# A change to a kernel

A Trainium2 kernel in raw Bass. Each change is traced through the code before it is run; then its result is given, and at the end why.

## The inputs

The reference program's inputs, by name, type and shape:

~~~text
x: float32 [8, 512, 512]
ctx_1024: float32 [8, 512, 512]
g_xattn: float32 [1]
g_ffn: float32 [1]
L0_xattn_Wq: float32 [1024, 512]
L0_xattn_bq: float32 [1024]
L0_xattn_Wk: float32 [1024, 512]
L0_xattn_bk: float32 [1024]
L0_xattn_Wv: float32 [1024, 512]
L0_xattn_bv: float32 [1024]
L0_xattn_Wo: float32 [512, 1024]
L0_ffn_w1: float32 [2048, 512]
L0_ffn_conv_w: float32 [2048, 1, 3]
L0_ffn_conv_b: float32 [2048]
L0_ffn_w2: float32 [512, 2048]
~~~

## The kernel

This version passes the check below.

~~~python
from contextlib import ExitStack
import concourse.bass as bass
from concourse import mybir
P = 128
ALU = mybir.AluOpType
ACT = mybir.ActivationFunctionType
F32 = mybir.dt.float32
F32R = mybir.dt.float32r
BF16 = mybir.dt.bfloat16
AX_X = mybir.AxisListType.X
NB, S, D = 8, 512, 512
H, DK = 16, 64
HD = H * DK
F = 2048
DC = D // P
TC = S // P
NP = H // 2
FC = F // P
LN_EPS = 1e-5
QUANT_EPS = 1e-5
ROUND = 1.5 * 2.0**23
UNITS = 2 * H
TASKS = []
for _p in range(NP):
    TASKS.append((4 * _p, 1, "K", (_p + 1) % NP, (_p + 1) // NP))
    TASKS.append((4 * _p + 1, 1, "Q", (_p + 1) % NP, (_p + 1) // NP))
    TASKS.append((4 * _p + 3, 1, "V", (_p + 2) % NP, (_p + 2) // NP))
TASKS += [(26, 0, "X", 0, 1), (26, 1, "X", 1, 1), (27, 0, "X", 2, 1), (28, 0, "X", 3, 1)]
TASKS.sort(key=lambda t: t[:2])
FIRST_TASKS = [t for t in TASKS if t[4] == 1]
NFIRST, NTASKS = len(FIRST_TASKS), len(TASKS)
class Batch:
    def __init__(self, b, first=False, last=False):
        self.b, self.first, self.last = b, first, last
    def upto(self, per_batch, n):
        return self.b * per_batch + n
def wait(eng, sem, value):
    if isinstance(value, int) and value <= 0:
        return
    eng.wait_ge(sem, value)
def wait_apart(eng, sem, value):
    eng.wait_ge(sem, value)
    eng.nop(nofuse=True)
def over_batches(eng, body):
    body(Batch(0, first=True))
    with eng.Fori(1, NB - 1) as b:
        body(Batch(b))
    body(Batch(NB - 1, last=True))
def attention_pass(nc, x, ctx_t, wq_t, wk_t, wv_t, bq, bk, bv, ident_dram, context_dram):
    with ExitStack() as stack:
        def sb(name, shape, dt):
            return stack.enter_context(nc.sbuf_tensor(name, shape, dt))
        def sem(name):
            return stack.enter_context(nc.semaphore(name))
        scores = stack.enter_context(nc.psum_tensor("scores", [P, 2, 2, S], F32))
        turned = stack.enter_context(nc.psum_tensor("turned", [P, 2, TC, P], F32))
        proj = stack.enter_context(nc.psum_tensor("proj", [P, S], F32))
        out_acc = stack.enter_context(nc.psum_tensor("out_acc", [P, S], F32))
        weights = {}
        for name in ("v", "k", "q"):
            weights[name] = (sb(f"w{name}H", [P, DC, HD], F32R), sb(f"w{name}L", [P, DC, HD], F32R))
        xnH, xnL = sb("xnH", [P, DC, S], F32R), sb("xnL", [P, DC, S], F32R)
        ctH, ctL = sb("ctH", [P, DC, S], F32R), sb("ctL", [P, DC, S], F32R)
        x_sb = sb("x_sb", [P, TC, D], F32)
        ct_raw = sb("ct_raw", [P, 2, S], F32)
        qHL = sb("qHL", [P, 2, 2, S], F32R)
        kHH = sb("kHH", [P, 2, 2, S], F32R)
        kL = sb("kL", [P, 2, S], F32R)
        vHL = sb("vHL", [P, 2, TC, 4, 2, DK], F32R)
        probs = sb("probs", [P, 2, 2, S], F32)
        ptH, ptL = sb("ptH", [P, TC, S], F32R), sb("ptL", [P, TC, S], F32R)
        low_rows = sb("low_rows", [DK, S], F32)
        context = sb("context", [P, 2, S], F32)
        ident = sb("ident_sb", [P, P], F32)
        bq_sb, bk_sb, bq8 = sb("bq_sb", [P, NP], F32), sb("bk_sb", [P, NP], F32), sb("bq8", [P, NP], F32)
        bv_sb = sb("bv_sb", [DK, H], F32)
        stats, mean_var = sb("stats", [P, TC, 6], F32), sb("mean_var", [P, TC, 2], F32)
        var_eps, rstd, minus_half = sb("var_eps", [P, TC], F32), sb("rstd", [P, TC], F32), sb("minus_half", [P, TC], F32)
        neg_max, row_sum, inv_sum = sb("neg_max", [P, 2, 2], F32), sb("row_sum", [P, 2, 2], F32), sb("inv_sum", [P, 2, 2], F32)
        consts_in = sem("consts_in")
        half_set, bias_scaled = sem("half_set"), sem("bias_scaled")
        stage_in = [sem("stage_in0"), sem("stage_in1")]
        weight_high, weight_low = sem("weight_high"), sem("weight_low")
        x_in = sem("x_in")
        ct_in = [sem("ct_in0"), sem("ct_in1")]
        ct_high, ct_low = sem("ct_high"), sem("ct_low")
        stats_done, var_done, rstd_done, xn_done = sem("stats_done"), sem("var_done"), sem("rstd_done"), sem("xn_done")
        mean_done = sem("mean_done")
        task_done, task_high, task_low = sem("task_done"), sem("task_high"), sem("task_low")
        k_copied = [sem("k_copied0"), sem("k_copied1")]
        scores_done, max_done, exp_done = sem("scores_done"), sem("max_done"), sem("exp_done")
        inv_done, probs_done = sem("inv_done"), sem("probs_done")
        turned_done, pt_high, pt_low = sem("turned_done"), sem("pt_high"), sem("pt_low")
        pv_done, low_rows_done, context_done = sem("pv_done"), sem("low_rows_done"), sem("context_done")
        stored = [sem("stored0"), sem("stored1")]
        order = [(w, c) for w in ("v", "k", "q") for c in range(DC)]
        arrived = {"v": DC, "k": 2 * DC, "q": 3 * DC}
        w_dram = {"q": wq_t, "k": wk_t, "v": wv_t}
        w_scale = {"q": float(DK) ** -0.5, "k": 1.0, "v": 1.0}
        def task_count(bt, n):
            return bt.upto(NTASKS, NFIRST + n + 1)
        def tasks_of(bt, u, part):
            return [(n, t[2], t[3], t[4]) for n, t in enumerate(TASKS)
                    if t[0] == u and t[1] == part and not (bt.last and t[4])]
        def done_tasks(bt, kind, which):
            for n, t in enumerate(TASKS):
                if t[2:4] == (kind, which):
                    if t[4] == 0:
                        return task_count(bt, n)
                    if bt.first:
                        return FIRST_TASKS.index(t) + 1
                    return bt.upto(NTASKS, NFIRST + n + 1 - NTASKS)
        def pt_half(pt, u):
            half = u % 2
            return pt[:, :, half * 2 * P:(half + 1) * 2 * P].rearrange("p c (q k) -> p c q k", q=2)
        def v_part(which, part):
            t = 2 * (which % 2)
            return vHL[:, which // 2 % 2, t:t + 2, :, part, :]
        def free_v(eng, bt, which, ahead):
            if bt is not None:
                wait(eng, pv_done, bt.upto(H, ahead * H + 4 * (which // 2) - 4))
        def free_pair(eng, bt, which, ahead):
            if bt is not None:
                wait(eng, scores_done, bt.upto(UNITS, ahead * UNITS + 4 * (which - 1)))
        block = stack.enter_context(nc.Block())
        @block.sync
        def _(sp):
            sp.dma_start(x_sb[:], x[0].rearrange("(t p) d -> p t d", p=P)).then_inc(x_in, 16)
            sp.dma_start(ident[:], ident_dram).then_inc(consts_in, 16)
            sp.dma_start(bq_sb[:], bq).then_inc(consts_in, 16)
            sp.dma_start(bk_sb[:], bk).then_inc(consts_in, 16)
            sp.dma_start(bv_sb[:], bv).then_inc(consts_in, 16)
            for i, (w, c) in enumerate(order):
                wait(sp, weight_low, i - 1)
                stage = probs[:, i % 2].rearrange("p a s -> p (a s)")
                sp.dma_start(stage, w_dram[w][c * P:(c + 1) * P, :]).then_inc(stage_in[i % 2], 16)
                if i < 2:
                    sp.dma_start(ct_raw[:, i], ctx_t[0, i * P:(i + 1) * P, :]).then_inc(ct_in[i], 16)
            for c in (2, 3):
                wait(sp, ct_low, c - 1)
                sp.dma_start(ct_raw[:, c % 2], ctx_t[0, c * P:(c + 1) * P, :]).then_inc(ct_in[c % 2], 16)
            def copy_k(bt, count, pair, ahead):
                sp.wait_ge(task_high, count)
                a = pair % 2
                sp.dma_start(kHH[64:128, a, 0].bitcast(F32), kHH[0:64, a, 0].bitcast(F32)).then_inc(k_copied[a], 16)
                sp.dma_start(kHH[0:64, a, 1].bitcast(F32), kHH[64:128, a, 1].bitcast(F32)).then_inc(k_copied[a], 16)
            copy_k(None, [t[2] for t in FIRST_TASKS].index("K") + 1, 0, 0)
            def body(bt):
                for u in range(UNITS):
                    if not bt.last:
                        if u == 2:
                            sp.wait_ge(task_done, done_tasks(bt, "X", TC - 1))
                            sp.dma_start(x_sb[:], x[bt.b + 1].rearrange("(t p) d -> p t d", p=P)).then_inc(x_in, 16)
                        if u in (4, 5):
                            sp.wait_ge(ct_low, bt.upto(DC, u - 1))
                            sp.dma_start(ct_raw[:, u % 2], ctx_t[bt.b + 1, (u - 4) * P:(u - 3) * P, :]).then_inc(ct_in[u % 2], 16)
                        if u == 25:
                            for c in (2, 3):
                                sp.wait_ge(ct_low, bt.upto(DC, DC + c - 1))
                                sp.dma_start(ct_raw[:, c % 2], ctx_t[bt.b + 1, c * P:(c + 1) * P, :]).then_inc(ct_in[c % 2], 16)
                    for n, kind, which, ahead in tasks_of(bt, u, 0) + tasks_of(bt, u, 1):
                        if kind == "K":
                            copy_k(bt, task_count(bt, n), which, ahead)
                    if u % 4 == 1 and not (bt.first and u == 1):
                        store(bt, u // 4 - 1)
                if bt.last:
                    store(bt, NP - 1)
            def store(bt, pair):
                sp.wait_ge(context_done, bt.upto(H, 2 * pair + 2))
                row = bt.b * NP + pair
                sp.dma_start(context_dram[row], context[:, pair % 2]).then_inc(stored[pair % 2], 16)
            over_batches(sp, body)
            for a in range(2):
                sp.wait_ge(stored[a], 16 * NB * NP // 2)
        @block.gpsimd
        def _(pool):
            pool.memset(minus_half[:], -0.5).then_inc(half_set, 1)
            pool.wait_ge(half_set, 1)
            def inverse_deviation(n):
                pool.wait_ge(var_done, n + 1)
                pool.tensor_tensor(rstd[:], var_eps[:], minus_half[:], ALU.pow).then_inc(rstd_done, 1)
            def context_low(base, c):
                pool.wait_ge(ct_high, base + c + 1)
                pool.tensor_tensor(ctL[:, c], ct_raw[:, c % 2], ctH[:, c].bitcast(F32), ALU.subtract).then_inc(ct_low, 1)
            def normalise(bt, u):
                for q in range(2):
                    if q == 0:
                        wait_apart(pool, inv_done, bt.upto(UNITS, u + 1))
                    tile = probs[:, u % 2, q]
                    pool.tensor_scalar(tile, tile, inv_sum[:, u % 2, q:q + 1], 1.0, ALU.mult, ALU.mult).then_inc(probs_done, 1)
            inverse_deviation(0)
            for c in range(DC):
                context_low(0, c)
            def body(bt):
                for u in range(UNITS):
                    normalise(bt, u)
                    if not bt.last:
                        if u == 14:
                            inverse_deviation(bt.b + 1)
                        if u in (24, 25):
                            for c in (2 * (u - 24), 2 * (u - 24) + 1):
                                context_low(bt.b * DC + DC, c)
            over_batches(pool, body)
        @block.scalar
        def _(act):
            def copy_scaled(out, in_, scale):
                return act.activation(out, in_, ACT.Copy, scale=scale)
            def context_high(base, c, count):
                act.wait_ge(ct_in[c % 2], base * 8 + 16 * (c // 2 + 1))
                if count is not None:
                    act.wait_ge(task_done, count)
                act.copy(ctH[:, c], ct_raw[:, c % 2]).then_inc(ct_high, 1)
            def high_part(bt, count, kind, which, ahead):
                act.wait_ge(task_done, count)
                if kind == "X":
                    dst = xnH[:, :, which * P:(which + 1) * P]
                    act.copy(dst, proj[:].rearrange("p (c q) -> p c q", c=DC)).then_inc(task_high, 1)
                elif kind == "V":
                    free_v(act, bt, which, ahead)
                    act.copy(v_part(which, 0), proj[:].rearrange("p (t h d) -> p t h d", t=2, h=4)).then_inc(task_high, 1)
                else:
                    free_pair(act, bt, which, ahead)
                    dst, bias = (qHL, bq8) if kind == "Q" else (kHH, bk_sb)
                    a = which % 2
                    act.activation(dst[0:64, a, 0], proj[0:64], ACT.Identity, bias=bias[0:64, which:which + 1])
                    act.activation(dst[64:128, a, 1], proj[64:128], ACT.Identity, bias=bias[64:128, which:which + 1]).then_inc(task_high, 1)
            act.wait_ge(consts_in, 64)
            act.mul(bq8[:], bq_sb[:], w_scale["q"]).then_inc(bias_scaled, 1)
            for c in (0, 1):
                context_high(0, c, None)
            for i, (w, c) in enumerate(order):
                act.wait_ge(stage_in[i % 2], 16 * (i // 2 + 1))
                copy_scaled(weights[w][0][:, c], probs[:, i % 2].rearrange("p a s -> p (a s)"), w_scale[w]).then_inc(weight_high, 1)
            for c in (2, 3):
                context_high(0, c, None)
            act.wait_ge(bias_scaled, 1)
            for n, t in enumerate(FIRST_TASKS):
                high_part(None, n + 1, t[2], t[3], 0)
            def exponentials(bt, u):
                act.wait_ge(max_done, bt.upto(UNITS, u + 1))
                wait(act, turned_done, bt.upto(UNITS, u - 1))
                wait(act, inv_done, bt.upto(UNITS, u - 1))
                for q in range(2):
                    act.activation(probs[:, u % 2, q], scores[:, u % 2, q], ACT.Exp, bias=neg_max[:, u % 2, q:q + 1],
                                   accum_out=row_sum[:, u % 2, q:q + 1]).then_inc(exp_done, 1)
            def turned_high(bt, u):
                act.wait_ge(turned_done, bt.upto(UNITS, u + 1))
                if u % 2 == 0:
                    wait(act, pv_done, bt.upto(H, u // 2))
                act.copy(pt_half(ptH, u), turned[:].rearrange("p q c k -> p c q k")).then_inc(pt_high, 1)
            def upper_rows(bt, h):
                act.wait_ge(pv_done, bt.upto(H, h + 1))
                wait(act, context_done, bt.upto(H, h))
                act.copy(low_rows[:], out_acc[64:128]).then_inc(low_rows_done, 1)
            exponentials(Batch(0), 0)
            def body(bt):
                for u in range(UNITS):
                    if not (bt.first and u == 0):
                        turned_high(bt, u - 1)
                    for n, kind, which, ahead in tasks_of(bt, u, 0):
                        high_part(bt, task_count(bt, n), kind, which, ahead)
                    if u % 2 == 1 and not (bt.first and u == 1):
                        upper_rows(bt, u // 2 - 1)
                    if not (bt.last and u == UNITS - 1):
                        exponentials(bt, u + 1)
                    for n, kind, which, ahead in tasks_of(bt, u, 1):
                        high_part(bt, task_count(bt, n), kind, which, ahead)
                    if u in (24, 25) and not bt.last:
                        last_reader = next(n for n, t in enumerate(TASKS) if t[2:] == ("K", NP - 1, 0))
                        for c in (2 * (u - 24), 2 * (u - 24) + 1):
                            context_high(bt.b * DC + DC, c, task_count(bt, last_reader))
                if bt.last:
                    turned_high(bt, UNITS - 1)
                    upper_rows(bt, H - 1)
            over_batches(act, body)
        @block.vector
        def _(dve):
            def layer_norm_stats(n):
                dve.wait_ge(x_in, n * 16 + 16)
                for t in range(TC):
                    ins = dve.bn_stats(stats[:, t], x_sb[:, t])
                ins.then_inc(stats_done, 1)
                wait_apart(dve, stats_done, n + 1)
                for t in range(TC):
                    ins = dve.bn_aggr(mean_var[:, t], stats[:, t])
                ins.then_inc(mean_done, 1)
                dve.wait_ge(mean_done, n + 1)
                dve.tensor_scalar(var_eps[:], mean_var[:, :, 1], LN_EPS, None, ALU.add).then_inc(var_done, 1)
            def layer_norm(n):
                dve.wait_ge(rstd_done, n + 1)
                for t in range(TC):
                    dve.tensor_scalar(x_sb[:, t], x_sb[:, t], mean_var[:, t, 0:1], rstd[:, t:t + 1],
                                      ALU.subtract, ALU.mult).then_inc(xn_done, 1)
            def low_part(bt, count, kind, which, ahead):
                dve.wait_ge(task_high, count)
                if kind == "X":
                    cols = slice(which * P, (which + 1) * P)
                    dve.tensor_tensor(xnL[:, :, cols], proj[:].rearrange("p (c q) -> p c q", c=DC), xnH[:, :, cols].bitcast(F32),
                                      ALU.subtract).then_inc(task_low, 1)
                elif kind == "V":
                    for t in range(2):
                        src = proj[:, t * 4 * DK:(t + 1) * 4 * DK].rearrange("p (h d) -> p h d", h=4)
                        ins = dve.tensor_tensor(v_part(which, 1)[:, t], src, v_part(which, 0)[:, t].bitcast(F32), ALU.subtract)
                    ins.then_inc(task_low, 1)
                else:
                    a, p = which % 2, slice(which, which + 1)
                    lo, hi = slice(0, 64), slice(64, 128)
                    src, bias = (qHL, bq8) if kind == "Q" else (kHH, bk_sb)
                    dst = (qHL[hi, a, 0], qHL[lo, a, 1]) if kind == "Q" else (kL[lo, a], kL[hi, a])
                    for head, rows in ((0, lo), (1, hi)):
                        ins = dve.scalar_tensor_tensor(dst[head], proj[rows], bias[rows, p], src[rows, a, head].bitcast(F32),
                                                       ALU.add, ALU.subtract)
                    ins.then_inc(task_low, 1)
            layer_norm_stats(0)
            for i, (w, c) in enumerate(order):
                dve.wait_ge(weight_high, i + 1)
                dve.scalar_tensor_tensor(weights[w][1][:, c], probs[:, i % 2].rearrange("p a s -> p (a s)"), w_scale[w],
                                         weights[w][0][:, c].bitcast(F32), ALU.mult, ALU.subtract).then_inc(weight_low, 1)
                if i == 0:
                    layer_norm(0)
            for n, t in enumerate(FIRST_TASKS):
                low_part(None, n + 1, t[2], t[3], 0)
            def row_max(bt, u):
                dve.wait_ge(scores_done, bt.upto(UNITS, u + 1))
                wait(dve, exp_done, bt.upto(2 * UNITS, 2 * u - 2))
                dve.tensor_reduce(neg_max[:, u % 2], scores[:, u % 2], AX_X, ALU.max, negate=True).then_inc(max_done, 1)
            def inverse_sum(bt, u):
                dve.wait_ge(exp_done, bt.upto(2 * UNITS, 2 * u + 2))
                wait(dve, probs_done, bt.upto(2 * UNITS, 2 * u - 2))
                dve.reciprocal(inv_sum[:, u % 2], row_sum[:, u % 2]).then_inc(inv_done, 1)
            def turned_low(bt, u):
                dve.wait_ge(pt_high, bt.upto(UNITS, u + 1))
                dve.tensor_tensor(pt_half(ptL, u), turned[:].rearrange("p q c k -> p c q k"), pt_half(ptH, u).bitcast(F32),
                                  ALU.subtract).then_inc(pt_low, 1)
            def add_context(bt, h):
                dve.wait_ge(low_rows_done, bt.upto(H, h + 1))
                if h % 2 == 0:
                    wait(dve, stored[h // 2 % 2], bt.upto(16 * NP // 2, 16 * (h // 4)))
                rows = slice(64 * (h % 2), 64 * (h % 2) + 64)
                dve.scalar_tensor_tensor(context[rows, h // 2 % 2], out_acc[0:64], bv_sb[:, h % H:h % H + 1], low_rows[:],
                                         ALU.add, ALU.add).then_inc(context_done, 1)
            row_max(Batch(0), 0)
            def body(bt):
                for u in range(UNITS):
                    inverse_sum(bt, u)
                    if not (bt.first and u == 0):
                        turned_low(bt, u - 1)
                    for n, kind, which, ahead in tasks_of(bt, u, 0):
                        low_part(bt, task_count(bt, n), kind, which, ahead)
                    if not (bt.last and u == UNITS - 1):
                        row_max(bt, u + 1)
                    if u % 2 == 1 and not (bt.first and u == 1):
                        add_context(bt, u // 2 - 1)
                    for n, kind, which, ahead in tasks_of(bt, u, 1):
                        low_part(bt, task_count(bt, n), kind, which, ahead)
                    if not bt.last and u == 10:
                        layer_norm_stats(bt.b + 1)
                    if not bt.last and u == 16:
                        layer_norm(bt.b + 1)
                if bt.last:
                    turned_low(bt, UNITS - 1)
                    add_context(bt, H - 1)
            over_batches(dve, body)
        @block.tensor
        def _(pe):
            def terms(high_low_a, high_low_b):
                (aH, aL), (bH, bL) = high_low_a, high_low_b
                return (aH, bH), (aL, bH), (aH, bL)
            def project(bt, count, kind, which, ahead):
                wait(pe, task_high, count - 1)
                wait(pe, task_low, count - 1)
                if kind == "X":
                    pe.wait_ge(xn_done, which + 1 if bt is None else bt.upto(TC, TC + which + 1))
                    for c in range(DC):
                        mm = pe.transpose(proj[:, c * P:(c + 1) * P], x_sb[:, which, c * P:(c + 1) * P], ident[:])
                elif kind == "V":
                    if ahead or bt is None:
                        pe.wait_ge(ct_low, DC if bt is None else bt.upto(DC, 2 * DC))
                    v = which // 2
                    for i in range(2):
                        t = 2 * (which % 2) + i
                        out = proj[:, i * 4 * DK:(i + 1) * 4 * DK]
                        n = 0
                        for c in range(DC):
                            for a, b in terms((ctH, ctL), weights["v"]):
                                mm = pe.matmul(out, a[:, c, t * P:(t + 1) * P], b[:, c, v * 4 * DK:(v + 1) * 4 * DK],
                                               start=(n == 0), stop=(n == 3 * DC - 1))
                                n += 1
                else:
                    n = 0
                    for c in range(DC):
                        for a, b in terms(weights[kind.lower()], (xnH, xnL) if kind == "Q" else (ctH, ctL)):
                            mm = pe.matmul(proj[:], a[:, c, which * P:(which + 1) * P], b[:, c], start=(n == 0), stop=(n == 3 * DC - 1))
                            n += 1
                mm.then_inc(task_done, 1)
            pe.wait_ge(consts_in, 64)
            for n, t in enumerate(FIRST_TASKS):
                if t[2] in "VKQ":
                    pe.wait_ge(weight_low, arrived[t[2].lower()])
                project(None, n + 1, t[2], t[3], 0)
            def score(bt, u):
                h = u // 2
                head, a = h % 2, h // 2 % 2
                wait(pe, exp_done, bt.upto(2 * UNITS, 2 * u - 2))
                if u % 4 == 0:
                    pe.wait_ge(task_low, task_upto(bt, "Q", h // 2))
                    pe.wait_ge(k_copied[a], bt.upto(32 * NP // 2, 32 * (h // 4 + 1)))
                rows = slice(64 * head, 64 * head + 64)
                for q in range(2):
                    cols = slice((2 * (u % 2) + q) * P, (2 * (u % 2) + q + 1) * P)
                    out = scores[:, u % 2, q]
                    pe.matmul(out, qHL[:, a, head, cols], kHH[:, a, head], start=True, stop=False)
                    mm = pe.matmul(out, qHL[rows, a, head, cols], kL[rows, a], start=False, stop=True)
                mm.then_inc(scores_done, 1)
            def task_upto(bt, kind, which):
                n = next(n for n, t in enumerate(TASKS) if t[2:4] == (kind, which % NP))
                return task_count(bt, n) if which == NP else done_tasks(bt, kind, which)
            def turn(bt, u):
                pe.wait_ge(probs_done, bt.upto(2 * UNITS, 2 * u + 2))
                wait(pe, pt_high, bt.upto(UNITS, u))
                wait(pe, pt_low, bt.upto(UNITS, u))
                for q in range(2):
                    for c in range(TC):
                        mm = pe.transpose(turned[:, q, c], probs[:, u % 2, q, c * P:(c + 1) * P], ident[:])
                mm.then_inc(turned_done, 1)
            def weigh(bt, h):
                pe.wait_ge(pt_high, bt.upto(UNITS, 2 * h + 2))
                pe.wait_ge(pt_low, bt.upto(UNITS, 2 * h + 2))
                if h % 4 == 0:
                    pe.wait_ge(task_low, done_tasks(bt, "V", 2 * (h // 4) + 1))
                wait(pe, context_done, bt.upto(H, h))
                for c in range(TC):
                    v = vHL[:, h // 4 % 2, c, h % 4].rearrange("p a d -> p (a d)")
                    pe.matmul(out_acc[:], v, ptH[:, c], start=(c == 0), stop=False)
                    mm = pe.matmul(out_acc[:], v, ptL[:, c], start=False, stop=(c == TC - 1))
                mm.then_inc(pv_done, 1)
            score(Batch(0, first=True), 0)
            def body(bt):
                for u in range(UNITS):
                    if not (bt.first and u == 0):
                        turn(bt, u - 1)
                    for n, kind, which, ahead in tasks_of(bt, u, 0):
                        project(bt, task_count(bt, n), kind, which, ahead)
                    if not (bt.last and u == UNITS - 1):
                        score(bt, u + 1)
                    for n, kind, which, ahead in tasks_of(bt, u, 1):
                        project(bt, task_count(bt, n), kind, which, ahead)
                    if u % 2 == 0 and not (bt.first and u == 0):
                        weigh(bt, u // 2 - 1)
                if bt.last:
                    turn(bt, UNITS - 1)
                    weigh(bt, H - 1)
            over_batches(pe, body)
def mlp_pass(nc, x, context_dram, wo_t, w1_t, w2_t, conv_w, conv_b, g_xattn, g_ffn, ident_dram, ident16_dram, out):
    with ExitStack() as stack:
        def sb(name, shape, dt):
            return stack.enter_context(nc.sbuf_tensor(name, shape, dt))
        def sem(name):
            return stack.enter_context(nc.semaphore(name))
        down_acc = stack.enter_context(nc.psum_tensor("down_acc", [P, TC, D], F32))
        wo_acc = stack.enter_context(nc.psum_tensor("wo_acc", [P, D], F32))
        up_acc = stack.enter_context(nc.psum_tensor("up_acc", [P, 2, S], F32))
        misc = stack.enter_context(nc.psum_tensor("misc", [P, S], F32))
        woH, woL = sb("woH", [P, NP, D], F32R), sb("woL", [P, NP, D], F32R)
        w1q, w2q = sb("w1q", [P, DC, F], BF16), sb("w2q", [P, FC, D], BF16)
        c_raw = sb("c_raw", [P, 2, S], F32)
        cH, cL = sb("cH", [P, NP, S], F32R), sb("cL", [P, NP, S], F32R)
        x1 = sb("x1", [P, 2, TC, D], F32)
        xn = sb("xn", [P, 2, D], F32)
        xq = sb("xq", [P, TC, D], BF16)
        xqT = sb("xqT", [P, 2, DC, S], BF16)
        up_scale, down_quant = sb("up_scale", [P, S], F32), sb("down_quant", [P, S], F32)
        diag = sb("diag", [P, TC, P], F32)
        hidden = sb("hidden", [P, 2, S + 2], F32)
        conv, left_tap = sb("conv", [P, 2, S], F32), sb("left_tap", [P, 2, S], F32)
        act_out = sb("act_out", [P, FC, S], F32)
        act_q = sb("act_q", [P, FC, S], BF16)
        act_max = sb("act_max", [P, 2, S], F32)
        ident, ident16, ones = sb("ident_m", [P, P], F32), sb("ident16_m", [P, P], BF16), sb("ones", [P, P], F32)
        taps, conv_bias = sb("taps", [P, FC, 3], F32), sb("conv_bias", [P, FC], F32)
        gates, tanh_gates = sb("gates", [P, 2], F32), sb("tanh_gates", [P, 2], F32)
        part_sum, abs_sum = sb("part_sum", [P, 2, 32], F32), sb("abs_sum", [P, 2], F32)
        w_mean, w_inv, down_gain = sb("w_mean", [P, 2], F32), sb("w_inv", [P, 2], F32), sb("down_gain", [P, 1], F32)
        stats, mean_var = sb("stats_m", [P, TC, 6], F32), sb("mean_var_m", [P, TC, 2], F32)
        var_eps, rstd, minus_half = sb("var_eps_m", [P, TC], F32), sb("rstd_m", [P, TC], F32), sb("minus_half_m", [P, TC], F32)
        up_max, up_step, up_inv, up_gain = (sb(n, [P, TC], F32) for n in ("up_max", "up_step", "up_inv", "up_gain"))
        down_max, down_step, down_inv, out_gain = (sb(n, [P, TC], F32) for n in ("down_max", "down_step", "down_inv", "out_gain"))
        consts_in, w_in, w_free, wo_high, wo_low = sem("consts_m"), sem("w_in"), sem("w_free"), sem("wo_high"), sem("wo_low")
        w_summed, w_total, w_ready = sem("w_summed"), sem("w_total"), sem("w_ready")
        zeros_set, half_set, ones_set, gates_done = sem("zeros_set"), sem("half_set_m"), sem("ones_set"), sem("gates_done")
        c_in = [sem(f"c_in{i}") for i in range(2)]
        c_high, c_low = sem("c_high"), sem("c_low")
        x_in = [sem("x_in_m0"), sem("x_in_m1")]
        wo_done, x1_done, var_done, rstd_done = sem("wo_done"), sem("x1_done"), sem("var_done_m"), sem("rstd_done_m")
        xq_done, xqT_turned, xqT_done = sem("xq_done"), sem("xqT_turned"), sem("xqT_done")
        up_diag, up_spread, up_scale_done = sem("up_diag"), sem("up_spread"), sem("up_scale_done")
        up_done, hidden_done, products_done, left_added, conv_done, act_done = (
            sem("up_done"), sem("hidden_done"), sem("products_done"), sem("left_added"), sem("conv_done"), sem("act_done"))
        act_max_done, max_turned, max_read = sem("act_max_done"), sem("max_turned"), sem("max_read")
        down_diag, down_spread, down_quant_done = sem("down_diag"), sem("down_spread"), sem("down_quant_done")
        scaled_even, scaled_odd, act_q_done = sem("scaled_even"), sem("scaled_odd"), sem("act_q_done")
        down_done, out_done = sem("down_done"), sem("out_done")
        stored = [sem("stored_m0"), sem("stored_m1")]
        dve_step = sem("dve_step")
        WO_AFTER = {9: 0, 11: 1, 13: 2, 15: 3}
        block = stack.enter_context(nc.Block())
        def over_batches2(eng, body):
            body(Batch(0, first=True), 0)
            with eng.Fori(0, (NB - 2) // 2) as two:
                body(Batch(two * 2 + 1), 1)
                body(Batch(two * 2 + 2), 0)
            body(Batch(NB - 1, last=True), 1)
        @block.sync
        def _(sp):
            def load_context(n, c):
                wait(sp, c_low, n * NP + c - 1)
                sp.dma_start(c_raw[:, c % 2], context_dram[n * NP + c]).then_inc(c_in[c % 2], 16)
            stage = act_out[:].rearrange("p c s -> p (c s)")
            sp.dma_start(stage[:, 0:NP * D].rearrange("p (c d) -> p c d", c=NP), wo_t.rearrange("(c p) d -> p c d", p=P)).then_inc(w_in, 16)
            sp.dma_start(ident[:], ident_dram).then_inc(consts_in, 16)
            sp.dma_start(ident16[:], ident16_dram).then_inc(consts_in, 16)
            sp.dma_start(taps[:], conv_w).then_inc(consts_in, 16)
            sp.dma_start(conv_bias[:], conv_b).then_inc(consts_in, 16)
            sp.dma_start(gates[:, 0:1], g_xattn).then_inc(consts_in, 16)
            sp.dma_start(gates[:, 1:2], g_ffn).then_inc(consts_in, 16)
            for c in range(2):
                load_context(0, c)
            sp.dma_start(x1[:, 0], x[0].rearrange("(t p) d -> p t d", p=P)).then_inc(x_in[0], 16)
            sp.wait_ge(wo_low, 1)
            sp.dma_start(stage[:].rearrange("p (c f) -> p c f", c=DC), w1_t.rearrange("(c p) f -> p c f", p=P)).then_inc(w_in, 16)
            for c in range(2, NP):
                load_context(0, c)
            sp.wait_ge(w_free, 1)
            sp.dma_start(stage[:].rearrange("p (c d) -> p c d", c=FC), w2_t.rearrange("(c p) d -> p c d", p=P)).then_inc(w_in, 16)
            def body(bt, par):
                if not bt.last:
                    for c in range(2):
                        load_context(bt.b + 1, c)
                    wait(sp, stored[1 - par], store_count(bt, par, 1 - par))
                    sp.dma_start(x1[:, 1 - par], x[bt.b + 1].rearrange("(t p) d -> p t d", p=P)).then_inc(x_in[1 - par], 16)
                    for c in range(2, NP):
                        load_context(bt.b + 1, c)
                for t in range(TC):
                    sp.wait_ge(out_done, bt.upto(TC, t + 1))
                    rows = out[bt.b].rearrange("(t p) d -> t p d", p=P)
                    sp.dma_start(rows[t], x1[:, par, t]).then_inc(stored[par], 16)
            def store_count(bt, par, of):
                return bt.upto(8 * TC, 8 * TC if par == 1 else 0)
            over_batches2(sp, body)
            for a in range(2):
                sp.wait_ge(stored[a], 16 * TC * NB // 2)
        @block.gpsimd
        def _(pool):
            pool.memset(minus_half[:], -0.5).then_inc(half_set, 1)
            pool.memset(ones[:], 1.0).then_inc(ones_set, 1)
            pool.memset(hidden[:], 0.0).then_inc(zeros_set, 1)
            pool.wait_ge(half_set, 1)
            def context_low(n, c):
                pool.wait_ge(c_high, n * NP + c + 1)
                pool.tensor_tensor(cL[:, c], c_raw[:, c % 2], cH[:, c].bitcast(F32), ALU.subtract).then_inc(c_low, 1)
            def inverse_deviation(n):
                pool.wait_ge(var_done, n + 1)
                pool.tensor_tensor(rstd[:], var_eps[:], minus_half[:], ALU.pow).then_inc(rstd_done, 1)
            for c in range(NP):
                context_low(0, c)
            inverse_deviation(0)
            def add_left_tap(bt, f):
                pool.wait_ge(products_done, bt.upto(FC, f + 1))
                pool.tensor_tensor(conv[:, f % 2], conv[:, f % 2], left_tap[:, f % 2], ALU.add).then_inc(left_added, 1)
            def body(bt, par):
                for f in range(FC):
                    add_left_tap(bt, f)
                    if f < NP and not bt.last:
                        context_low(bt.b + 1, f)
                if not bt.last:
                    inverse_deviation(bt.b + 1)
                pool.wait_ge(down_quant_done, bt.upto(1, 1))
                for f in range(1, FC, 2):
                    pool.tensor_tensor(act_out[:, f], act_out[:, f], down_quant[:], ALU.mult).then_inc(scaled_odd, 1)
            over_batches2(pool, body)
        @block.scalar
        def _(act):
            act.wait_ge(consts_in, 96)
            act.activation(tanh_gates[:], gates[:], ACT.Tanh).then_inc(gates_done, 1)
            act.wait_ge(w_in, 16)
            stage = act_out[:].rearrange("p c s -> p (c s)")
            act.copy(woH[:], stage[:, 0:NP * D].rearrange("p (c d) -> p c d", c=NP)).then_inc(wo_high, 1)
            def context_high(n, c, count):
                act.wait_ge(c_in[c % 2], 64 * n + 16 * (c // 2 + 1))
                wait(act, wo_done, count)
                act.copy(cH[:, c], c_raw[:, c % 2]).then_inc(c_high, 1)
            def copy_xqT(n, par, t):
                act.wait_ge(xqT_turned, n * TC + t + 1)
                cols = misc[:].bitcast(BF16)[:, 0:D].rearrange("p (c q) -> p c q", c=DC)
                act.copy(xqT[:, par, :, t * P:(t + 1) * P], cols).then_inc(xqT_done, 1)
            def copy_up_scale(n):
                act.wait_ge(up_spread, n + 1)
                wait(act, hidden_done, n * FC)
                act.copy(up_scale[:], misc[:]).then_inc(up_scale_done, 1)
            for c in range(NP):
                context_high(0, c, 0)
            for t in range(TC):
                copy_xqT(0, 0, t)
            copy_up_scale(0)
            def tap_products(bt, f):
                act.wait_ge(hidden_done, bt.upto(FC, f + 1))
                act.activation(left_tap[:, f % 2], hidden[:, f % 2, 0:S], ACT.Copy, scale=taps[:, f, 0:1])
                wait(act, act_done, bt.upto(FC, f - 1))
                act.activation(conv[:, f % 2], hidden[:, f % 2, 1:S + 1], ACT.Identity, bias=conv_bias[:, f:f + 1],
                               scale=taps[:, f, 1:2]).then_inc(products_done, 1)
            def silu(bt, f):
                act.wait_ge(conv_done, bt.upto(FC, f + 1))
                if f == 0 and bt.first:
                    act.wait_ge(w_free, 2)
                if f == 0:
                    wait(act, act_q_done, bt.upto(FC, 0))
                act.activation(act_out[:, f], conv[:, f % 2], ACT.Silu).then_inc(act_done, 1)
            def body(bt, par):
                for f in range(FC):
                    if f >= 2:
                        silu(bt, f - 2)
                    tap_products(bt, f)
                    if f < NP and not bt.last:
                        context_high(bt.b + 1, f, bt.upto(TC, TC))
                silu(bt, FC - 2)
                silu(bt, FC - 1)
                act.wait_ge(down_spread, bt.upto(1, 1))
                wait(act, scaled_even, bt.upto(FC // 2, 0))
                wait(act, scaled_odd, bt.upto(FC // 2, 0))
                act.copy(down_quant[:], misc[:]).then_inc(down_quant_done, 1)
                if not bt.last:
                    for t in range(TC):
                        copy_xqT(bt.b + 1, 1 - par, t)
                    copy_up_scale(bt.b + 1)
            over_batches2(act, body)
        @block.vector
        def _(dve):
            class Chain:
                def __init__(self, before):
                    self.before, self.n = before, 0
                def then(self, ins, apart=False):
                    self.n += 1
                    ins.then_inc(dve_step, 1)
                    (wait_apart if apart else wait)(dve, dve_step, self.before + self.n)
            stage = act_out[:].rearrange("p c s -> p (c s)")
            def add_attention(n, par, t):
                dve.wait_ge(wo_done, n * TC + t + 1)
                if t == 0:
                    dve.wait_ge(x_in[par], (n + 1 + (par == 0)) * 8)
                dve.scalar_tensor_tensor(x1[:, par, t], wo_acc[:], tanh_gates[:, 0:1], x1[:, par, t], ALU.mult, ALU.add).then_inc(x1_done, 1)
                dve.wait_ge(x1_done, n * TC + t + 1)
                return dve.bn_stats(stats[:, t], x1[:, par, t])
            def variances(chain, n, last_stats):
                chain.then(last_stats, apart=True)
                for t in range(TC):
                    ins = dve.bn_aggr(mean_var[:, t], stats[:, t])
                chain.then(ins)
                dve.tensor_scalar(var_eps[:], mean_var[:, :, 1], LN_EPS, None, ALU.add).then_inc(var_done, 1)
            def quantise_tile(chain, n, par, t):
                if t == 0:
                    dve.wait_ge(rstd_done, n + 1)
                tile, col = xn[:, t % 2], slice(t, t + 1)
                chain.then(dve.tensor_scalar(tile, x1[:, par, t], mean_var[:, t, 0:1], rstd[:, col], ALU.subtract, ALU.mult))
                chain.then(dve.tensor_reduce(up_max[:, col], tile, AX_X, ALU.max, apply_absolute_value=True))
                chain.then(dve.tensor_scalar(up_step[:, col], up_max[:, col], QUANT_EPS, 1 / 127, ALU.max, ALU.mult))
                chain.then(dve.reciprocal(up_inv[:, col], up_step[:, col]))
                dve.tensor_scalar(up_gain[:, col], up_step[:, col], w_mean[:, 0:1], None, ALU.mult)
                chain.then(dve.tensor_scalar(tile, tile, up_inv[:, col], ROUND, ALU.mult, ALU.add))
                wait(dve, xqT_turned, n * TC + t + 1 - TC)
                dve.tensor_scalar(xq[:, t], tile, ROUND, None, ALU.subtract).then_inc(xq_done, 1)
                ins = dve.tensor_scalar(diag[:, t], ident[:], up_gain[:, col], None, ALU.mult)
                if t == TC - 1:
                    ins.then_inc(up_diag, 1)
            head = Chain(0)
            dve.wait_ge(consts_in, 96)
            dve.wait_ge(zeros_set, 1)
            dve.wait_ge(wo_high, 1)
            dve.tensor_tensor(woL[:], stage[:, 0:NP * D].rearrange("p (c d) -> p c d", c=NP), woH[:].bitcast(F32), ALU.subtract).then_inc(wo_low, 1)
            dve.wait_ge(gates_done, 1)
            def quantise_weight(i, wq):
                dve.wait_ge(w_in, 32 + 16 * i)
                head.then(dve.tensor_reduce(part_sum[:, i], stage.rearrange("p (a b) -> p a b", a=32), AX_X, ALU.add, apply_absolute_value=True))
                dve.tensor_reduce(abs_sum[:, i:i + 1], part_sum[:, i], AX_X, ALU.add).then_inc(w_summed, 1)
                dve.wait_ge(w_total, i + 1)
                head.then(dve.tensor_scalar(w_mean[:, i:i + 1], misc[:, 0:1], 1.0 / (D * F), QUANT_EPS, ALU.mult, ALU.max))
                head.then(dve.reciprocal(w_inv[:, i:i + 1], w_mean[:, i:i + 1]))
                head.then(dve.tensor_scalar(stage, stage, w_inv[:, i:i + 1], ROUND, ALU.mult, ALU.add))
                head.then(dve.tensor_scalar(stage, stage, ROUND, 1.0, ALU.subtract, ALU.min))
                dve.tensor_scalar(wq[:].rearrange("p c s -> p (c s)"), stage, -1.0, None, ALU.max).then_inc(w_free, 1)
            quantise_weight(0, w1q)
            for t in range(TC):
                ins = add_attention(0, 0, t)
            variances(head, 0, ins)
            for t in range(TC):
                quantise_tile(head, 0, 0, t)
            quantise_weight(1, w2q)
            head.then(dve.tensor_scalar(down_gain[:], w_mean[:, 1:2], tanh_gates[:, 1:2], None, ALU.mult))
            HEAD = head.n
            OWN, AHEAD = 4, 2 + TC * 5
            def scale_hidden(bt, f):
                dve.wait_ge(up_done, bt.upto(FC, f + 1))
                if f == 0:
                    dve.wait_ge(up_scale_done, bt.upto(1, 1))
                wait(dve, conv_done, bt.upto(FC, f - 1))
                dve.tensor_tensor(hidden[:, f % 2, 1:S + 1], up_acc[:, f % 2], up_scale[:], ALU.mult).then_inc(hidden_done, 1)
            def add_right_tap(bt, f):
                dve.wait_ge(left_added, bt.upto(FC, f + 1))
                dve.scalar_tensor_tensor(conv[:, f % 2], hidden[:, f % 2, 2:S + 2], taps[:, f, 2:3], conv[:, f % 2],
                                         ALU.mult, ALU.add).then_inc(conv_done, 1)
            def body(bt, par):
                chain = Chain(bt.upto(OWN + AHEAD, HEAD))
                for f in range(FC):
                    if f >= 2:
                        add_right_tap(bt, f - 2)
                    scale_hidden(bt, f)
                    if f in WO_AFTER and not bt.last:
                        last_stats = add_attention(bt.b + 1, 1 - par, WO_AFTER[f])
                    if f == 12:
                        dve.wait_ge(act_done, bt.upto(FC, FC // 2))
                        dve.tensor_reduce(act_max[:, 0], act_out[:, 0:FC // 2].rearrange("p f s -> p s f"), AX_X, ALU.max,
                                          apply_absolute_value=True)
                add_right_tap(bt, FC - 2)
                add_right_tap(bt, FC - 1)
                if not bt.last:
                    variances(chain, bt.b + 1, last_stats)
                dve.wait_ge(act_done, bt.upto(FC, FC))
                chain.then(dve.tensor_reduce(act_max[:, 1], act_out[:, FC // 2:].rearrange("p f s -> p s f"), AX_X, ALU.max,
                                             apply_absolute_value=True))
                dve.tensor_tensor(act_max[:, 0], act_max[:, 0], act_max[:, 1], ALU.max).then_inc(act_max_done, 1)
                dve.wait_ge(max_turned, bt.upto(1, 1))
                ins = dve.tensor_reduce(down_max[:], misc[:].rearrange("p (t k) -> p t k", t=TC), AX_X, ALU.max)
                chain.then(ins)
                chain.then(dve.tensor_scalar(down_step[:], down_max[:], QUANT_EPS, 1 / 127, ALU.max, ALU.mult))
                chain.then(dve.reciprocal(down_inv[:], down_step[:]))
                dve.tensor_scalar(out_gain[:], down_step[:], down_gain[:], None, ALU.mult)
                for t in range(TC):
                    ins = dve.tensor_scalar(diag[:, t], ident[:], down_inv[:, t:t + 1], None, ALU.mult)
                ins.then_inc(down_diag, 1)
                dve.wait_ge(down_quant_done, bt.upto(1, 1))
                for f in range(FC):
                    if f % 2 == 0:
                        dve.tensor_tensor(act_out[:, f], act_out[:, f], down_quant[:], ALU.mult).then_inc(scaled_even, 1)
                        wait_apart(dve, scaled_even, bt.upto(FC // 2, f // 2 + 1))
                    else:
                        wait_apart(dve, scaled_odd, bt.upto(FC // 2, f // 2 + 1))
                    dve.tensor_scalar(act_q[:, f], act_out[:, f], ROUND, ROUND, ALU.add, ALU.subtract).then_inc(act_q_done, 1)
                    if f % 4 == 3 and not bt.last:
                        quantise_tile(chain, bt.b + 1, 1 - par, f // 4)
                if not bt.last:
                    assert chain.n == OWN + AHEAD
                for t in range(TC):
                    if t == 0:
                        dve.wait_ge(down_done, bt.upto(1, 1))
                    dve.scalar_tensor_tensor(x1[:, par, t], down_acc[:, t], out_gain[:, t:t + 1], x1[:, par, t], ALU.mult, ALU.add).then_inc(out_done, 1)
            over_batches2(dve, body)
        @block.tensor
        def _(pe):
            def wo_tile(n, t):
                if t == 0:
                    pe.wait_ge(c_low, n * NP + NP)
                wait(pe, x1_done, n * TC + t)
                i = 0
                for c in range(NP):
                    for a, b in ((cH, woH), (cL, woH), (cH, woL)):
                        mm = pe.matmul(wo_acc[:], a[:, c, t * P:(t + 1) * P], b[:, c], start=(i == 0), stop=(i == 3 * NP - 1))
                        i += 1
                mm.then_inc(wo_done, 1)
            def turn_xq(n, t, spread_before):
                pe.wait_ge(xq_done, n * TC + t + 1)
                if t > 0:
                    pe.wait_ge(xqT_done, n * TC + t)
                else:
                    wait(pe, down_quant_done, spread_before)
                out = misc[:].bitcast(BF16)
                for c in range(DC):
                    mm = pe.transpose(out[:, c * P:(c + 1) * P], xq[:, t, c * P:(c + 1) * P], ident16[:])
                mm.then_inc(xqT_turned, 1)
            def spread_up_scale(n):
                pe.wait_ge(up_diag, n + 1)
                pe.wait_ge(xqT_done, n * TC + TC)
                pe.matmul(misc[:], ones[:], diag[:].rearrange("p t k -> p (t k)"), start=True, stop=True).then_inc(up_spread, 1)
            pe.wait_ge(ones_set, 1)
            pe.wait_ge(consts_in, 96)
            pe.wait_ge(w_summed, 1)
            pe.matmul(misc[:, 0:1], ones[:], abs_sum[:, 0:1], start=True, stop=True).then_inc(w_total, 1)
            pe.wait_ge(wo_low, 1)
            for t in range(TC):
                wo_tile(0, t)
            for t in range(TC):
                turn_xq(0, t, 0)
            spread_up_scale(0)
            pe.wait_ge(w_summed, 2)
            pe.wait_ge(up_scale_done, 1)
            pe.matmul(misc[:, 0:1], ones[:], abs_sum[:, 1:2], start=True, stop=True).then_inc(w_total, 1)
            def up(bt, par, f):
                wait(pe, hidden_done, bt.upto(FC, f - 1))
                for c in range(DC):
                    mm = pe.matmul(up_acc[:, f % 2], w1q[:, c, f * P:(f + 1) * P], xqT[:, par, c], start=(c == 0), stop=(c == DC - 1))
                mm.then_inc(up_done, 1)
            def down(bt, f):
                pe.wait_ge(act_q_done, bt.upto(FC, f + 1))
                if f == 0:
                    wait(pe, out_done, bt.upto(TC, 0))
                for t in range(TC):
                    mm = pe.matmul(down_acc[:, t], act_q[:, f, t * P:(t + 1) * P], w2q[:, f], start=(f == 0), stop=(f == FC - 1))
                if f == FC - 1:
                    mm.then_inc(down_done, 1)
            def body(bt, par):
                for f in range(FC):
                    up(bt, par, f)
                    if f in WO_AFTER and not bt.last:
                        wo_tile(bt.b + 1, WO_AFTER[f])
                pe.wait_ge(act_max_done, bt.upto(1, 1))
                for t in range(TC):
                    mm = pe.transpose(misc[:, t * P:(t + 1) * P], act_max[:, 0, t * P:(t + 1) * P], ident[:])
                mm.then_inc(max_turned, 1)
                pe.wait_ge(down_diag, bt.upto(1, 1))
                pe.matmul(misc[:], ones[:], diag[:].rearrange("p t k -> p (t k)"), start=True, stop=True).then_inc(down_spread, 1)
                for f in range(FC):
                    down(bt, f)
                    if f % 4 == 3 and not bt.last:
                        turn_xq(bt.b + 1, f // 4, bt.upto(1, 1))
                if not bt.last:
                    spread_up_scale(bt.b + 1)
            over_batches2(pe, body)
def gated_cross_attention_block(nc, x, ctx_t, wq_t, wk_t, wv_t, bq, bk, bv, wo_t, w1_t, w2_t, conv_w, conv_b,
                                g_xattn, g_ffn, ident, ident16, out):
    context_dram = nc.dram_tensor("context_dram", [NB * NP, P, S], F32).ap()
    attention_pass(nc, x, ctx_t, wq_t, wk_t, wv_t, bq, bk, bv, ident, context_dram)
    mlp_pass(nc, x, context_dram, wo_t, w1_t, w2_t, conv_w, conv_b, g_xattn, g_ffn, ident, ident16, out)
def kernel(x, ctx_1024, g_xattn, g_ffn, L0_xattn_Wq, L0_xattn_bq, L0_xattn_Wk, L0_xattn_bk, L0_xattn_Wv, L0_xattn_bv,
           L0_xattn_Wo, L0_ffn_w1, L0_ffn_conv_w, L0_ffn_conv_b, L0_ffn_w2):
    import ml_dtypes
    import numpy as np
    import concourse.bacc as bacc
    from concourse.bass_utils import run_bass_kernel_spmd
    def turned(a, *axes):
        return np.ascontiguousarray(np.transpose(np.asarray(a), axes or None))
    arrays = {
        "x": np.ascontiguousarray(x),
        "ctx_t": turned(ctx_1024, 0, 2, 1),
        "wq_t": turned(L0_xattn_Wq), "wk_t": turned(L0_xattn_Wk), "wv_t": turned(L0_xattn_Wv),
        "bq": turned(np.reshape(L0_xattn_bq, (NP, P))), "bk": turned(np.reshape(L0_xattn_bk, (NP, P))),
        "bv": turned(np.reshape(L0_xattn_bv, (H, DK))),
        "wo_t": turned(L0_xattn_Wo), "w1_t": turned(L0_ffn_w1), "w2_t": turned(L0_ffn_w2),
        "conv_w": turned(np.reshape(L0_ffn_conv_w, (FC, P, 3)), 1, 0, 2),
        "conv_b": turned(np.reshape(L0_ffn_conv_b, (FC, P))),
        "g_xattn": np.ascontiguousarray(np.broadcast_to(np.reshape(g_xattn, (1, 1)), (P, 1))),
        "g_ffn": np.ascontiguousarray(np.broadcast_to(np.reshape(g_ffn, (1, 1)), (P, 1))),
        "ident": np.eye(P, dtype=np.float32),
        "ident16": np.eye(P, dtype=ml_dtypes.bfloat16),
    }
    nc = bacc.Bacc("TRN2", target_bir_lowering=False, num_devices=1)
    args = {name: nc.dram_tensor(f"in_{name}", a.shape, mybir.dt.from_np(a.dtype), kind="ExternalInput").ap()
            for name, a in arrays.items()}
    out = nc.dram_tensor("out_x", (NB, S, D), F32, kind="ExternalOutput").ap()
    gated_cross_attention_block(nc, **args, out=out)
    result = run_bass_kernel_spmd(nc, [{f"in_{name}": a for name, a in arrays.items()}], core_ids=[0])
    return result.results[0]["out_x"]
~~~

## The check

Each version is built for the chip and then run in the instruction-level simulator with its race detector on. The run must end, and the outputs must be finite and agree with the reference within bounds. A version can fail by a data race, a semaphore race, a deadlock, NaN or inf, wrong values, a read of memory that it has not written, or a refusal by the build. The simulator fills memory that was never written with NaN and refuses most reads of bytes that still belong to an earlier tile.

## Change 1, to the kernel above

~~~diff
--- before.py
+++ after.py
@@ -340,10 +340,14 @@
                 dve.scalar_tensor_tensor(context[rows, h // 2 % 2], out_acc[0:64], bv_sb[:, h % H:h % H + 1], low_rows[:],
                                          ALU.add, ALU.add).then_inc(context_done, 1)
             row_max(Batch(0), 0)
+            def low_parts_after(bt, u):
+                for n, kind, which, ahead in tasks_of(bt, u % UNITS, 1):
+                    low_part(bt, task_count(bt, n - (NTASKS if u < 0 else 0)), kind, which, ahead)
             def body(bt):
                 for u in range(UNITS):
                     inverse_sum(bt, u)
                     if not (bt.first and u == 0):
+                        low_parts_after(bt, u - 1)
                         turned_low(bt, u - 1)
                     for n, kind, which, ahead in tasks_of(bt, u, 0):
                         low_part(bt, task_count(bt, n), kind, which, ahead)
@@ -351,8 +355,6 @@
                         row_max(bt, u + 1)
                     if u % 2 == 1 and not (bt.first and u == 1):
                         add_context(bt, u // 2 - 1)
-                    for n, kind, which, ahead in tasks_of(bt, u, 1):
-                        low_part(bt, task_count(bt, n), kind, which, ahead)
                     if not bt.last and u == 10:
                         layer_norm_stats(bt.b + 1)
                     if not bt.last and u == 16:
~~~

### Trace

1. The diff, hunk by hunk.
 - Hunk 1 adds `low_parts_after(bt, u)`. It runs `low_part` for the part-1 tasks of unit `u % UNITS`, with index `n - NTASKS` when `u < 0`. In `body` it is called with `u - 1`, between `inverse_sum(bt, u)` and `turned_low(bt, u - 1)`. It touches `proj`, `qHL`, `kHH`, `kL`, `vHL`, `xnH`, `xnL`, `bq8`, `bk_sb`, `task_high` and `task_low`.
 - Hunk 2 removes the part-1 `low_part` loop at the end of the unit.

2. Constants. `TASKS` holds 3*8 + 4 = 28 entries, so NTASKS = 28. Those with `t[4] == 1` are K and Q of p=7, V of p=6 and p=7, and four X, so NFIRST = 8. The last entry, n=27, is (31, 1, "V", 1, 1).

3. Does the delay form a cycle inside a batch? Take K at unit 0 of the first batch, count 9.
 - PE runs `score(1)`, then `project` K. ACT runs `exponentials(1)`, then the high part.
 - VectorE now does that low part in unit 1, after `inverse_sum(1)`, which needs `exp_done` 4. ACT issued both exponentials before K's high part, so they wait on nothing VectorE has postponed.
 - Q at (1,1) has `wait(pe, task_low, count - 1)`. K's low part comes before `row_max(2)` on VectorE and needs nothing from Q.
 - No cycle here.

4. Tight places in the middle.
 - X2 at (27,0) waits for the low part of X1 (26,1). VectorE does it in unit 27 after `inverse_sum(27)`, whose exponentials belong to ACT unit 26.
 - X3 at (28,0) waits for V (27,1), done in VectorE unit 28 before `turned_low(27)`.
 - `score(4p+4)` in PE unit 4p+3 needs Q from (4p+1,1), now finished in VectorE unit 4p+2.
 - `weigh(8)` at unit 18 needs V 5, tasked at unit 15 and finished in unit 16.
 - ACT's `context_high` at unit 24 waits for `task_done` of K (24,1). That K waits for V (23,1)'s low part, reached in VectorE unit 24 after exponentials that ACT issued in unit 23.
 - All are met.

5. Does the later read of `proj` race with the next projection? `project` waits for both `task_high` and `task_low` at `count - 1`, so the overwrite still follows the postponed read. The destination slots were released to ACT by `free_v` and `free_pair`, and `low_part` starts with `dve.wait_ge(task_high, count)`. Consumers wait on `task_low`. The moved instructions read and write nothing that `inverse_sum` or `turned_low` writes. Ordered.

6. The batch boundary into a middle batch. At u=0, `low_parts_after(bt, -1)` takes unit -1 % 32 = 31, so n=27. The count is `task_count(bt, -1)` = 28b + 8 - 1 + 1 = 28b + 8. For b=1 that is 36, the previous batch's value for its own n=27: 0 + 8 + 27 + 1 = 36. Correct for b=1 to 6. The first batch skips u=0, and its prologue tasks already gave `task_low` 8.

7. The boundary into the last batch, b=7. Is the carried-over V of batch 6 still processed?
 - In batch 6, `bt.last` is false, so PE and ACT run the project and high part of (31,1,V,1,1): `task_done` and `task_high` reach 28*6 + 8 + 28 = 204.
 - Its low part is left to batch 7's u=0, which calls `tasks_of(bt, 31, 1)`. That function ends in `not (bt.last and t[4])`. Here `bt.last` is true and `t[4]` is 1, so the list is empty.
 - No instruction is emitted, and `task_low` stays at 203.

8. Who needs 204? PE in batch 7, unit 0, runs `turn` for the previous unit, `score(1)`, then `project` for K with count 28*7 + 8 + 0 + 1 = 205. It begins with `wait(pe, task_low, count - 1)`, that is 204.
 - The next `task_low` increment would be VectorE's low part for that same K, in unit 1, behind `dve.wait_ge(task_high, 205)`.
 - `task_high` 205 needs ACT's `act.wait_ge(task_done, 205)`, which needs PE's K projection.
 - That is a closed cycle: PE on `task_low`, ACT on `task_done`, VectorE on `task_high`. No other line increments `task_low`.

9. Could the missing low half of V show as wrong values or unwritten data first? Its reader is `weigh(0)` at PE unit 2 of batch 7, queued behind the stuck project. `vHL` with the stale low half is therefore never read there.

10. Forecast. Batches 0 to 6 should run in order without a race. The missing low part at the entry to the last batch is fixed by the emitted code, so the stall occurs on every schedule, before any stale operand is used. The expected first failure is a deadlock in batch 7.

Verdict before the run: it deadlocks (chance of passing: 2 in 100).

### Result

The version deadlocked.

~~~text
DeadlockException: Deadlock detected!
simulate(): machine quiescent with 32 timeline(s) still parked — deadlock:
  core 0 I-1871: parked on SemWait { wait: SyncWait { sync_type: semaphore, id: 117, ant_name: Some("task_done"), wait_mode: sem_ge_imm, wait_value: Some(205), wait_reg: None }, receive_overhead_ns: 4 }
  core 0 I-306: parked on SemWait { wait: SyncWait { sync_type: semaphore, id: 118, ant_name: Some("task_high"), wait_mode: sem_ge_imm, wait_value: Some(205), wait_reg: None }, receive_overhead_ns: 0 }
  core 0 I-3320: parked on SemWait { wait: SyncWait { sync_type: semaphore, id: 118, ant_name: Some("task_high"), wait_mode: sem_ge_imm, wait_value: Some(205), wait_reg: None }, receive_overhead_ns: 7 }
  core 0 I-6365: parked on SemWait { wait: SyncWait { sync_type: semaphore, id: 119, ant_name: Some("task_low"), wait_mode: sem_ge_imm, wait_value: Some(204), wait_reg: None }, receive_overhead_ns: 29 }
[cut]
~~~

## Trying a fix

Steps 7 and 8 found this fault: PE parks on `task_low` 204, ACT on `task_done` 205, VectorE and SP's `copy_k` on `task_high` 205. The repair must select unit -1's tasks by the previous batch, which is never last, while keeping count 28b + 8.

~~~diff
--- before.py
+++ after.py
@@ -342,5 +342,6 @@
             row_max(Batch(0), 0)
             def low_parts_after(bt, u):
-                for n, kind, which, ahead in tasks_of(bt, u % UNITS, 1):
+                owner = Batch(bt.b) if u < 0 else bt
+                for n, kind, which, ahead in tasks_of(owner, u % UNITS, 1):
                     low_part(bt, task_count(bt, n - (NTASKS if u < 0 else 0)), kind, which, ahead)
             def body(bt):
~~~

Batch 7 now emits V's low part at unit 0, lifting `task_low` from 203 to 204 and releasing PE's K projection. Its `task_high` 204 comes from batch 6, so no new cycle forms. Middle batches emit what they did before, and units from 0 on keep the last-batch filter. The remaining risk is a fault in the last batch or `mlp_pass` that the stall hid; the recounted waits show none. Chance of passing: 94 in 100.

The patched version passed the check.

The run confirms that unit -1's tasks need the flags of the batch that owns them: the last batch now ends without deadlock or race, and the outputs agree; the patched version was not run on a chip. This cures the fault and gives up no part of the change: every low part stays where the change put it. No other call of `tasks_of` reaches back to an earlier batch, so no second place needs mending.

## Why change 1 failed

The deciding rule comes from the code: a postponed task must be filtered by the batch that owns it, because PE and ACT issued its projection and high part under that batch's flags. The first kernel did each low part of `body` inside the owning batch's own unit, and that protected these lines.

A chip would hang too: the next `task_low` increment lies behind the wait itself, and the Trainium skill's page "Debugging Trainium Hangs" lists unsatisfiable semaphore waits as a cause.

The trace in hindsight. The trace's forecast was right, by the real cause; step 7 decided it.

Step 5 is false in one clause: "The destination slots were released to ACT by `free_v` and `free_pair`" covers V, K and Q only. For "X", `high_part` calls neither; `xnH` is released by `act.wait_ge(task_done, count)`, since the X transpose follows the earlier Q matmuls on PE. Step 8's "It begins with" is also inexact: `project` first runs `wait(pe, task_high, count - 1)`, which is met here, and the `task_low` wait comes second.

The recounts of 28 tasks, 8 first tasks and 36 agree with the code. The patched version keeps the postponed placement, which settles in the simulator the cycle and ordering doubts of steps 3 to 6. Step 9 holds: `weigh(0)` lies behind the stuck projection.

To carry over. When a change carries work over from one batch into the next, check at the last batch that the filter choosing that work uses the flags of the batch that produced it, and recount each semaphore across that boundary.
